# A change to a kernel

A Trainium2 kernel in raw Bass. Each change is traced through the code before it is run; then its result is given, and at the end why.

## The inputs

From the reference program:

~~~python
kernel_name = 'mk_seq_preln_d1_jaxref_r2_7b48f2'
_drawn_inputs = setup_inputs
def setup_inputs(seed: int=0):
    np.random.seed(seed)
    _w = jnp.asarray
    def _L0_attn_setup():
        import jax, jax.numpy as jnp
        import numpy as np
        D_MODEL = 512
        D_STATE = 128
        key = jax.random.key(seed)
        ks = jax.random.split(key, 16)
        dm, ds = (D_MODEL, D_STATE)
        def lin(kw, kb, out_f, in_f):
            bound = 1.0 / np.sqrt(in_f)
            W = jax.random.uniform(kw, (out_f, in_f), jnp.float32, -bound, bound)
            b = jax.random.uniform(kb, (out_f,), jnp.float32, -bound, bound)
            return (W, b)
        x = jax.random.normal(ks[0], (8, 1024, dm), jnp.float32)
        A = jax.random.normal(ks[1], (ds, ds), jnp.float32) * 0.05
        B_w, B_b = lin(ks[2], ks[3], ds, dm)
        C_w, C_b = lin(ks[4], ks[5], dm, ds)
        D_w, D_b = lin(ks[6], ks[7], dm, dm)
        s_w1, s_b1 = lin(ks[8], ks[9], dm // 2, dm)
        s_w2, s_b2 = lin(ks[10], ks[11], ds, dm // 2)
        g_w, g_b = lin(ks[12], ks[13], dm, dm)
        return {'x': x, 'A': A, 'B_w': B_w, 'B_b': B_b, 'C_w': C_w, 'C_b': C_b, 'D_w': D_w, 'D_b': D_b, 's_w1': s_w1, 's_b1': s_b1, 's_w2': s_w2, 's_b2': s_b2, 'g_w': g_w, 'g_b': g_b}
    _L0_attn_in = _L0_attn_setup()
    def _L0_ffn_setup():
        import jax, jax.numpy as jnp
        import numpy as np
        B, S, H, E = (2, 4096, 512, 8)
        SCALE = 0.5
        key = jax.random.key(seed)
        k1, k2 = jax.random.split(key)
        x = jax.random.normal(k1, (B, S, H), dtype=jnp.float32)
        gate_w = jax.random.normal(k2, (E, H), dtype=jnp.float32) * 0.02
        coeff = SCALE * (1.0 + 0.05 * jnp.arange(E, dtype=jnp.float32))
        expert_w = coeff[:, None, None] * jnp.eye(H, dtype=jnp.float32)
        return {'x': x, 'gate_w': gate_w, 'expert_w': expert_w}
    _L0_ffn_in = _L0_ffn_setup()
    _d = {'L0_attn_x': _L0_attn_in['x'], 'L0_attn_A': _L0_attn_in['A'], 'L0_attn_B_w': _L0_attn_in['B_w'], 'L0_attn_B_b': _L0_attn_in['B_b'], 'L0_attn_C_w': _L0_attn_in['C_w'], 'L0_attn_C_b': _L0_attn_in['C_b'], 'L0_attn_D_w': _L0_attn_in['D_w'], 'L0_attn_D_b': _L0_attn_in['D_b'], 'L0_attn_s_w1': _L0_attn_in['s_w1'], 'L0_attn_s_b1': _L0_attn_in['s_b1'], 'L0_attn_s_w2': _L0_attn_in['s_w2'], 'L0_attn_s_b2': _L0_attn_in['s_b2'], 'L0_attn_g_w': _L0_attn_in['g_w'], 'L0_attn_g_b': _L0_attn_in['g_b'], 'L0_ffn_gate_w': _L0_ffn_in['gate_w'], 'L0_ffn_expert_w': _L0_ffn_in['expert_w']}
    _x0 = _d['L0_attn_x']
    _d['L0_attn_x'] = jax.random.normal(jax.random.fold_in(jax.random.key(seed), 1), (2, 4096, 512), dtype=_x0.dtype)
    del _x0
    return _d
def setup_inputs(seed=0):
    import zlib
    import numpy as np
    out = dict(_drawn_inputs(seed))
    spreads = {}
    factors = {'L0_attn_B_b': 8.0,
     'L0_attn_D_b': 4.368,
     'L0_attn_s_w1': 6.165,
     'L0_attn_s_b1': 46.174,
     'L0_attn_s_w2': 6.0,
     'L0_attn_s_b2': 64.0,
     'L0_attn_g_b': 8.0}
    for name, (base, spread) in spreads.items():
        noise = np.random.default_rng([zlib.crc32(name.encode()), seed]).standard_normal(out[name].shape)
        drawn = base * np.exp(spread * noise) if base else spread * noise
        out[name] = jnp.asarray(drawn.astype(out[name].dtype))
    for name, factor in factors.items():
        out[name] = (out[name] * factor).astype(out[name].dtype)
    return out
~~~

## The kernel

This version passes the check below. Parts that the changes do not touch are left out, as marked.

~~~python
import concourse.bass as bass
from concourse import mybir
from contextlib import ExitStack
def preln_ssm_moe_kernel(nc, x, A, B_w, B_b, C_w, C_b, D_w, D_b, s_w1, s_b1, s_w2, s_b2, g_w, g_b,
                         gate_w, expert_w, out):
    f32, f32r, bf16, i32 = mybir.dt.float32, mybir.dt.float32r, mybir.dt.bfloat16, mybir.dt.int32
    ALU, ACT, AX = mybir.AluOpType, mybir.ActivationFunctionType, mybir.AxisListType
    P = 128
    NB, S, D = x.shape
    NS = A.shape[0]
    DH = s_w1.shape[0]
    E = expert_w.shape[0]
    KD, KH = D // P, DH // P
    EPS = 1e-5
    TB = 512
    SB = TB // NB
    NT = TB // P
    NBLK = NB * S // TB
    LASTB = NBLK - 1
    J = 4
    CH = SB // J
    CW = CH * NB
    EC = (CH + 1) * NB
    KIN = J.bit_length() - 1
    LEVELS = [2 ** i for i in range(CH.bit_length())]
    NSTEP = 1 + KIN + len(LEVELS)
    POWERS = list(range(1, J + 1)) + [J * o for o in LEVELS[1:]]
    RW = D + 4
    MEAN, RSTD, TID = D, D + 1, D + 2
    REG = NB * S + P
    DUMMY = E * REG
    SLOTS = NB * S // P + E - 1
    OOB = NB * S
    RING = 3
    M = 4
    FULL = SLOTS // M
    EARLY = ((NBLK - 2) * TB // P - (E - 1)) // M
    FIRST = EARLY * M
    SC_RANK, SC_COUNT, SC_TURN = 2 * NT * E, 4 * NT * E, 2 * P
    x_t = [x[n].rearrange("(b t p) d -> b p t d", t=SB // P, p=P) for n in range(NB)]
    out_rows = out.rearrange("n s d -> (n s) d")
    routed = nc.dram_tensor("routed_rows", (DUMMY + P, RW), f32, kind="Internal").ap()
    def wait(eng, sem, value):
        if not isinstance(value, int) or value > 0:
            eng.wait_ge(sem, value)
    with ExitStack() as keep:
        def psum(name):
            return keep.enter_context(nc.psum_tensor(name, [P, 512], f32))
        def sem(name):
            return keep.enter_context(nc.semaphore(name))
        def kb(name, shape, dt=f32):
            return keep.enter_context(nc.sbuf_tensor(name, shape, dt))
        Y = [psum(f"y{i}") for i in range(NT)]
        G, TP, SA, SC = psum("gates"), psum("turned"), psum("scan"), psum("scores")
        XT_BANKS = [SA, TP, SC, G]
        raw = kb("raw_weights", [P, RING, KD, D])
        ident = kb("ident", [P, P])
        tri, ones = kb("strictly_before", [P, P], bf16), kb("ones", [P, P], bf16)
# ... lines 59 to 73 left out
        rs1, mhalf = kb("ln1_rstd", [P, NT]), kb("minus_half", [P, NT])
# ... lines 75 to 85 left out
        upto, before, shift = kb("taken_upto", [1, E]), kb("taken_before", [1, E]), kb("taken_shift", [1, E])
# ... lines 87 to 94 left out
        with ExitStack() as main:
            def sb(name, shape, dt=f32):
                return main.enter_context(nc.sbuf_tensor(name, shape, dt))
# ... lines 98 to 102 left out
            AT = pair("A_powers", [P, len(POWERS), NS])
# ... lines 104 to 108 left out
            silu = sb("silu", [P, KH, TB])
# ... lines 110 to 114 left out
        with ExitStack() as later:
            We = [later.enter_context(nc.sbuf_tensor("expert" + h, [P, E, KD, D], f32r)) for h in ("_hi", "_lo")]
        z2 = z[:].rearrange("p j c n -> p (j c n)")
        powT, powP = xn2[:].rearrange("p t d -> p (t d)"), gate[:].rearrange("p t d -> p (t d)")
        bias_c = gbias[0]
        raw_C, raw_A, raw_gate = silu[:, 0, :], silu[:, 1, 0:NS], z2[0:E, :]
        S_ = {}
        for name in ("bias_loaded cols_loaded aux_loaded xin_loaded consts_made consts2_made pad_made ident_made "
                     "bias_sum w_turned w_hi w_lo pow_psum pow_copied pow_hi pow_lo "
                     "stats1 mv1_ready ve1_ready rstd1_ready xn_ready xT_psum xT_hi xT_lo "
                     "s1_psum s1_sig silu_ready silu_hi silu_lo bt_psum s2_psum sel_ready "
                     "scan_psum scan_sum scan_hi scan_lo down_psum h_sum h_hi h_lo carry_ready "
                     "g_psum g_sum gate_ready bias_gated biased y_psum yg_ready x1_ready "
                     "stats2 mv2_ready ve2_ready rstd2_ready mean_copied xn2_ready x2T_psum x2T_hi x2T_lo "
                     "scoresT_psum scoresT_ready scores_psum scores_ready top_ready hit_ready cand_ready best_ready bounded_ready onehot_ready "
                     "rank_psum pos_ready picked_ready run_ready destf_ready dest_ready ids_ready ends_ready pad_sent "
                     "expert_turned expert_hi expert_full expert_lo expert_lo_pool table_step slot_iota_made expert_table row_table "
                     "slot_norm slot_turned slot_hi slot_lo slot_psum slot_base slot_ids slot_result").split():
            S_[name] = sem(name)
        raw_loaded = [sem(f"raw_loaded{r}") for r in range(RING)]
# ... lines 135 to 143 left out
        def by_block(bank):
            return bank[:].rearrange("p (k t) -> p k t", k=KD)
        def token_order(t):
            return t[:].rearrange("p (n c j) -> p j c n", n=NB, j=J)
        JOBS = []
        for k in range(KD):
            JOBS.append((0, [(raw[:, 0, f, k * P:(k + 1) * P], f * P, P) for f in range(KH)], DH,
                         [h[:, k, :] for h in s1T]))
        JOBS.append((0, [(raw[:, 0, 2, k * P:(k + 1) * P], k * NS, P) for k in range(KD)], KD * NS,
                     [h[:].rearrange("p k n -> p (k n)") for h in BwT]))
        JOBS.append((0, [(raw[:, 0, 3, k * P:(k + 1) * P], k * NS, P) for k in range(KH)], KH * NS,
                     [h[:].rearrange("p k n -> p (k n)") for h in s2T]))
        for r, w in ((1, DwT), (2, GwT)):
            for k in range(KD):
                JOBS.append((r, [(raw[:, r, f, k * P:(k + 1) * P], f * P, P) for f in range(KD)], D,
                             [h[:, k, :] for h in w]))
        JOBS.append((None, [(raw_C[:, f * P:(f + 1) * P], f * P, P) for f in range(KD)], D, [h[:] for h in CwT]))
        JOBS.append((None, [(raw_gate[:, k * P:(k + 1) * P], k * E, E) for k in range(KD)], KD * E,
                     [gateT[:, :, h, :] for h in range(2)]))
        RAW_NEED = [48, 16, 16]
        PREP_BANKS = Y + [G, TP, SA]
        def job_view(j):
            _, _, n, dst = JOBS[j]
            bank = PREP_BANKS[j % len(PREP_BANKS)][:, 0:n]
            return bank.rearrange("p (k e) -> p k e", e=E) if len(dst[0].shape) == 3 else bank
        PK = [1] + [2 ** i for i in range(1, POWERS[-1].bit_length() - 1)]
        def tslot(k):
            i = POWERS.index(k)
            return powT[:, i * NS:(i + 1) * NS]
        def pslot(k):
            i = PK.index(k)
            return raw_A if k == 1 else powP[:, i * NS:(i + 1) * NS]
        ROUNDS = [[("T", 1, 0, 0)], [("T", 2, 1, 1), ("P", 2, 1, 1)],
                  [("T", 3, 1, 2), ("T", 4, 2, 2), ("P", 4, 2, 2)]]
        for k in PK[2:]:
            ROUNDS.append([("T", 2 * k, k, k)] + ([("P", 2 * k, k, k)] if 2 * k in PK else []))
        PREP = []
        for n in range(max(len(JOBS), len(ROUNDS))):
            PREP += [("job", n)] * (n < len(JOBS)) + [("pow", n)] * (n < len(ROUNDS))
        EBANKS = [G] + Y
        NE = E * KD
        NEB = len(EBANKS)
        E_STEPS = [10, 13, 17, 22, 28]
# ... lines 187 to 199 left out
        def _(sp):
            def load_x(b):
                wait(sp, S_["xn_ready"], NT * b)
                for n in range(NB):
                    sp.dma_start(xin[:, 2 * n:2 * n + 2, :], x_t[n][b] if isinstance(b, int)
                                 else x_t[n][bass.ds(b, 1)].rearrange("o p t d -> p (o t) d")
                                 ).then_inc(S_["xin_loaded"], 16)
            def load_residual(b, q, turn):
                wait(sp, rows_sent[q], 16 * NT * turn)
                for n in range(NB):
                    sp.dma_start(xrow[q][:, 2 * n:2 * n + 2, 0:D], x_t[n][b] if isinstance(b, int)
                                 else x_t[n][bass.ds(b, 1)].rearrange("o p t d -> p (o t) d")
                                 ).then_inc(xres_loaded[q], 16)
            sp.dma_start(raw[:, 0, 0:KH], s_w1.rearrange("(f p) d -> p f d", p=P)).then_inc(raw_loaded[0], 16)
            sp.dma_start(raw[:, 0, 2], B_w).then_inc(raw_loaded[0], 16)
            sp.dma_start(raw[:, 0, 3, 0:DH], s_w2).then_inc(raw_loaded[0], 16)
            load_x(0)
            sp.dma_start(raw[:, 1], D_w.rearrange("(f p) d -> p f d", p=P)).then_inc(raw_loaded[1], 16)
            sp.dma_start(raw[:, 2], g_w.rearrange("(f p) d -> p f d", p=P)).then_inc(raw_loaded[2], 16)
            load_residual(0, 0, 0)
            load_x(1)
            load_residual(1, 1, 0)
            load_x(2)
            sp.wait_ge(S_["pad_made"], 1)
            sp.dma_start(routed[DUMMY:DUMMY + P, :], padrow[:]).then_inc(S_["pad_sent"], 16)
            sp.wait_ge(S_["w_turned"], len(JOBS))
# ... lines 226 to 259 left out
                load_slot(s, s % M)
        @block.gpsimd
        def _(pool):
            made = [nc.gpsimd.memset(ident[:], 0.0), nc.gpsimd.memset(tri[:], 1.0),
                    nc.gpsimd.memset(ones[:], 1.0), nc.gpsimd.memset(mhalf[:], -0.5),
                    nc.gpsimd.memset(padrow[:], 0.0),
                    nc.gpsimd.memset(xrow[0][:, :, D:RW], 0.0), nc.gpsimd.memset(xrow[1][:, :, D:RW], 0.0),
                    nc.gpsimd.memset(ends[:, 0:NB], 0.0),
# ... lines 268 to 285 left out
            def rstd1(b):
                counted_waits(pool, (S_["mv1_ready"], b + 1))
                nc.gpsimd.tensor_scalar(ve1[:], mv1[:, :, 1], EPS, None, ALU.add).then_inc(S_["ve1_ready"], 1)
                pool.wait_ge(S_["ve1_ready"], b + 1)
                wait(pool, S_["xn_ready"], NT * b)
                nc.gpsimd.tensor_tensor(rs1[:], ve1[:], mhalf[:], ALU.pow).then_inc(S_["rstd1_ready"], 1)
# ... lines 292 to 306 left out
            def scatter(b, q):
                counted_waits(pool, (S_["dest_ready"], b + 1), (S_["rstd2_ready"], b + 1),
                              (S_["mean_copied"], b + 1), (S_["ids_ready"], b + 3))
                for i in range(NT):
                    nc.gpsimd.indirect_dma_start(
                        out=routed, out_offset=bass.IndirectOffsetOnAxis(ap=dest[q][:, i:i + 1], axis=0),
                        in_=xrow[q][:, i, :], in_offset=None).then_inc(rows_sent[q], 16)
            def bias(b, q, turn, i):
                if i == 0:
                    pool.wait_ge(xres_loaded[q], 16 * NB * (turn + 1))
                pool.wait_ge(S_["gate_ready"], NT * b + i + 1)
                wait(pool, S_["biased"], NT * b + i - 1)
                nc.gpsimd.tensor_tensor(gbias[i % 2][:], gate[:, i, :], bias_y[:], ALU.mult
                                        ).then_inc(S_["bias_gated"], 1)
                pool.wait_ge(S_["bias_gated"], NT * b + i + 1)
                nc.gpsimd.tensor_tensor(xrow[q][:, i, 0:D], xrow[q][:, i, 0:D], gbias[i % 2][:], ALU.add
                                        ).then_inc(S_["biased"], 1)
# ... lines 324 to 330 left out
                    scatter(b - 2, q)
                for i in range(NT):
                    bias(b, q, turn, i)
            pool.wait_ge(S_["bias_sum"], 1)
            rstd1(0)
            for b in range(3):
                body(b, b % 2, b // 2)
# ... lines 338 to 378 left out
            for m in range(M):
                pool.wait_ge(out_sent[m], 16 * len(range(m, SLOTS, M)))
        @block.scalar
        def _(act):
            act.dma_start(raw_A, A).then_inc(S_["aux_loaded"], 16)
            act.dma_start(bias_y[:], D_b.partition_broadcast(P)).then_inc(S_["bias_loaded"], 16)
            act.dma_start(bias_g[:], g_b.partition_broadcast(P)).then_inc(S_["bias_loaded"], 16)
            act.dma_start(bias_c[:], C_b.partition_broadcast(P)).then_inc(S_["bias_loaded"], 16)
            act.dma_start(raw_C.rearrange("p (f s) -> p f s", f=KD), C_w.rearrange("(f p) s -> p f s", p=P)
                          ).then_inc(S_["aux_loaded"], 16)
            act.dma_start(raw_gate, gate_w).then_inc(S_["aux_loaded"], 16)
            for m in range(KH):
                act.dma_start(b1[:, m:m + 1], s_b1[m * P:(m + 1) * P].unsqueeze(1)).then_inc(S_["cols_loaded"], 16)
            act.dma_start(b2[:], s_b2.unsqueeze(1)).then_inc(S_["cols_loaded"], 16)
            act.dma_start(bB[:], B_b.unsqueeze(1)).then_inc(S_["cols_loaded"], 16)
            copied = 0
            for what, n in PREP:
                if what == "pow":
                    act.wait_ge(S_["pow_psum"], n + 1)
                    for i, (side, k, _, _) in enumerate(ROUNDS[n]):
                        nc.scalar.activation(tslot(k) if side == "T" else pslot(k), SC[:, i * NS:(i + 1) * NS],
                                             ACT.Copy).then_inc(S_["pow_copied"], 1)
                    copied += len(ROUNDS[n])
                else:
                    act.wait_ge(S_["w_turned"], n + 1)
                    nc.scalar.activation(JOBS[n][3][0], job_view(n), ACT.Copy).then_inc(S_["w_hi"], 1)
            act.wait_ge(S_["pow_copied"], copied)
            nc.scalar.activation(AT[0][:].rearrange("p k s -> p (k s)"), powT[:, 0:len(POWERS) * NS],
                                 ACT.Copy).then_inc(S_["pow_hi"], 1)
            act.wait_ge(S_["cols_loaded"], 16 * (KH + 2))
            def tail_hi(b, i):
                act.wait_ge(S_["x2T_psum"], NT * b + i + 1)
                nc.scalar.activation(x2T[0][:, :, i % 2 * P:(i % 2 + 1) * P], by_block(turn_bank(b, i)), ACT.Copy
                                     ).then_inc(S_["x2T_hi"], 1)
# ... lines 413 to 418 left out
            def body(b):
                tail = not (isinstance(b, int) and b == 0)
                for i in range(NT):
                    act.wait_ge(S_["xT_psum"], NT * b + i + 1)
                    nc.scalar.activation(xT[0][:, :, i * P:(i + 1) * P], by_block(XT_BANKS[i]), ACT.Copy
                                         ).then_inc(S_["xT_hi"], 1)
                for m in range(KH):
                    act.wait_ge(S_["s1_psum"], KH * b + m + 1)
                    wait(act, S_["silu_lo"], KH * (b - 1) + m + 1)
                    nc.scalar.activation(silu[:, m, :], (TP, G)[m][:], ACT.Sigmoid, bias=b1[:, m:m + 1]
                                         ).then_inc(S_["s1_sig"], 1)
                    act.wait_ge(S_["silu_ready"], KH * b + m + 1)
                    nc.scalar.activation(sT[0][:, m, :], silu[:, m, :], ACT.Copy).then_inc(S_["silu_hi"], 1)
                act.wait_ge(S_["s2_psum"], b + 1)
                nc.scalar.activation(sel[:], SC[:], ACT.Sigmoid, bias=b2[:]).then_inc(S_["sel_ready"], 1)
                if tail:
                    tail_hi(b - 1, 0)
# ... lines 436 to 482 left out
        def _(dve):
            def ln1_stats(b, i):
                if i == 0:
                    dve.wait_ge(S_["xin_loaded"], 16 * NB * (b + 1))
                nc.vector.bn_stats(st1[:, i, :], xin[:, i, :]).then_inc(S_["stats1"], 1)
            def ln1_mv(b):
                counted_waits(dve, (S_["stats1"], NT * (b + 1)), (S_["rstd1_ready"], b))
                for i in range(NT):
                    ins = nc.vector.bn_aggr(mv1[:, i, :], st1[:, i, :])
                ins.then_inc(S_["mv1_ready"], 1)
            def normalise1(b, first=0, end=NT):
                dve.wait_ge(S_["rstd1_ready"], b + 1)
                dve.wait_ge(S_["mv1_ready"], b + 1)
                wait(dve, S_["xT_psum"], NT * b)
                for i in range(first, end):
                    nc.vector.tensor_scalar(xn[:, i, :], xin[:, i, :], mv1[:, i, 0:1], rs1[:, i:i + 1],
                                            ALU.subtract, ALU.mult).then_inc(S_["xn_ready"], 1)
            dve.wait_ge(S_["bias_loaded"], 48)
            nc.vector.tensor_tensor(bias_y[:], bias_y[:], bias_c[:], ALU.add).then_inc(S_["bias_sum"], 1)
            for i in range(NT):
                ln1_stats(0, i)
            ln1_mv(0)
            for j, (_, _, _, dst) in enumerate(JOBS):
                dve.wait_ge(S_["w_hi"], j + 1)
                nc.vector.tensor_tensor(dst[1], job_view(j), dst[0].bitcast(f32), ALU.subtract).then_inc(S_["w_lo"], 1)
                if j == len(JOBS) // 2:
                    normalise1(0)
            dve.wait_ge(S_["pow_hi"], 1)
            nc.vector.tensor_tensor(AT[1][:].rearrange("p k s -> p (k s)"), powT[:, 0:len(POWERS) * NS],
                                    AT[0][:].rearrange("p k s -> p (k s)").bitcast(f32),
                                    ALU.subtract).then_inc(S_["pow_lo"], 1)
            def split(hi, lo, src, n):
                dve.wait_ge(S_["scan_sum"], n)
                nc.vector.tensor_copy(hi, src).then_inc(S_["scan_hi"], 1)
                dve.wait_ge(S_["scan_hi"], n)
                nc.vector.tensor_tensor(lo, src, hi.bitcast(f32), ALU.subtract).then_inc(S_["scan_lo"], 1)
# ... lines 519 to 546 left out
            def ln2_stats(b, q, i):
                dve.wait_ge(S_["x1_ready"], NT * b + i + 1)
                nc.vector.bn_stats(st2[:, i, :], xrow[q][:, i, 0:D]).then_inc(S_["stats2"], 1)
            def ln2_mv(b):
                counted_waits(dve, (S_["stats2"], NT * (b + 1)), (S_["rstd2_ready"], b), (S_["mean_copied"], b))
                for i in range(NT):
                    ins = nc.vector.bn_aggr(mv2[:, i, :], st2[:, i, :])
                ins.then_inc(S_["mv2_ready"], 1)
# ... lines 555 to 562 left out
            def tail_lo(b, i):
                dve.wait_ge(S_["x2T_hi"], NT * b + i + 1)
                hi, lo = [h[:, :, i % 2 * P:(i % 2 + 1) * P] for h in x2T]
                nc.vector.tensor_tensor(lo, by_block(turn_bank(b, i)), hi.bitcast(f32), ALU.subtract
                                        ).then_inc(S_["x2T_lo"], 1)
# ... lines 568 to 572 left out
                nc.vector.tensor_reduce(top[:], scores[:], AX.X, ALU.max).then_inc(S_["top_ready"], 1)
# ... lines 574 to 580 left out
                nc.vector.tensor_reduce(best[:], cand[:], AX.X, ALU.min).then_inc(S_["best_ready"], 1)
# ... lines 582 to 603 left out
            def then(ins):
                steps[0] += 1
                ins.then_inc(S_["table_step"], 1)
                dve.wait_ge(S_["table_step"], steps[0])
            def list_tiles(round_up):
                then(nc.vector.scalar_tensor_tensor(count[:], e_iota[0:1, 0, :], -float(REG), run[0:1, :],
                                                    ALU.mult, ALU.add))
                then(nc.vector.tensor_scalar(tiles_i[:], count[:], float(round_up), None, ALU.add))
                then(nc.vector.tensor_scalar(tiles_s[:], tiles_i[:], P.bit_length() - 1, None, ALU.arith_shift_right))
                then(nc.vector.tensor_copy(tiles_f[:], tiles_s[:]))
                then(nc.vector.tensor_tensor(tiles_f[:], tiles_f[:], taken[:, 0:E], ALU.subtract))
                then(nc.vector.tensor_tensor_scan(cum[:], tiles_f[:], zeros[:], 0.0, ALU.add, ALU.add))
                then(nc.vector.tensor_tensor(shift[:], taken[:, 1:], taken[:, 0:E], ALU.subtract))
                then(nc.vector.tensor_tensor(shift[:], shift[:], tiles_f[:], ALU.subtract))
                then(nc.vector.tensor_scalar(gap[:], shift[:], float(P), float(REG), ALU.mult, ALU.add))
            def slot_experts(first, n):
# ... lines 620 to 635 left out
            def take_first():
                then(nc.vector.tensor_scalar(upto[:], cum[:], float(FIRST), None, ALU.min))
                then(nc.vector.tensor_tensor(before[:], cum[:], tiles_f[:], ALU.subtract))
                then(nc.vector.tensor_scalar(before[:], before[:], float(FIRST), None, ALU.min))
                then(nc.vector.tensor_tensor(taken[:, 0:E], upto[:], before[:], ALU.subtract))
            def body(b, q, turn):
# ... lines 642 to 648 left out
                                            ).then_inc(S_["xT_lo"], 1)
                if tail:
                    gated(old)
                if ahead:
                    ln1_stats(b + 1, 0)
                    ln1_stats(b + 1, 1)
                for m in range(KH):
                    dve.wait_ge(S_["s1_sig"], KH * b + m + 1)
                    nc.vector.scalar_tensor_tensor(silu[:, m, :], (TP, G)[m][:], b1[:, m:m + 1], silu[:, m, :],
                                                   ALU.add, ALU.mult).then_inc(S_["silu_ready"], 1)
                    if tail:
                        ln2_stats(old, oldq, 2 * m)
                    dve.wait_ge(S_["silu_hi"], KH * b + m + 1)
                    nc.vector.tensor_tensor(sT[1][:, m, :], silu[:, m, :], sT[0][:, m, :].bitcast(f32),
                                            ALU.subtract).then_inc(S_["silu_lo"], 1)
                    if tail:
                        ln2_stats(old, oldq, 2 * m + 1)
                if tail:
                    ln2_mv(old)
                if ahead:
                    ln1_stats(b + 1, 2)
                    ln1_stats(b + 1, 3)
                    ln1_mv(b + 1)
# ... lines 672 to 699 left out
                    normalise1(b + 1, 0, 1)
                else:
                    list_tiles(0)
                over(b, 3)
                if tail:
                    tail_lo(old, 3)
                over(b, 4)
# ... lines 707 to 789 left out
            for s in range(1, 2 * M):
                slot(s, s % M, s // M)
                if s == 1:
                    take_first()
                elif s == 2:
                    list_tiles(P - 1)
                elif s == 4:
                    slot_experts(FIRST, SLOTS - FIRST)
                elif s == 6:
                    slot_rows(FIRST, SLOTS - FIRST)
# ... lines 800 to 806 left out
        def _(pe):
            def mm3(dst, left, right, first=True, last=True):
                nc.tensor.matmul(dst, left[0], right[0], start=first, stop=False)
                nc.tensor.matmul(dst, left[0], right[1], start=False, stop=False)
                return nc.tensor.matmul(dst, left[1], right[0], start=False, stop=last)
            pe.wait_ge(S_["ident_made"], 1)
            pe.wait_ge(S_["aux_loaded"], 48)
            copied = 0
            for what, n in PREP:
                if what == "pow":
                    wait(pe, S_["pow_copied"], copied)
                    for i, (side, k, a, m) in enumerate(ROUNDS[n]):
                        dst = SC[:, i * NS:(i + 1) * NS]
                        if a == 0:
                            ins = nc.tensor.transpose(dst, raw_A, ident[:])
                        elif side == "T":
                            ins = nc.tensor.matmul(dst, pslot(a), tslot(m), start=True, stop=True)
                        else:
                            ins = nc.tensor.matmul(dst, tslot(a), pslot(m), start=True, stop=True)
                    ins.then_inc(S_["pow_psum"], 1)
                    copied += len(ROUNDS[n])
                else:
                    r, turns, _, _ = JOBS[n]
                    if r is not None:
                        pe.wait_ge(raw_loaded[r], RAW_NEED[r])
                    if n >= len(PREP_BANKS):
                        pe.wait_ge(S_["w_lo"], n + 1 - len(PREP_BANKS))
                    for src, at, rows_in in turns:
                        ins = nc.tensor.transpose(PREP_BANKS[n % len(PREP_BANKS)][:, at:at + rows_in], src,
                                                  ident[0:rows_in, 0:rows_in])
                    ins.then_inc(S_["w_turned"], 1)
            pe.wait_ge(S_["w_lo"], len(JOBS))
            pe.wait_ge(S_["pow_copied"], copied)
            pe.wait_ge(S_["consts2_made"], 4)
            def dense(dst, i, w, part, closed):
                for k in (0, 1) if part == 0 else (2, 3):
                    ins = mm3(dst[:], [h[:, k, i * P:(i + 1) * P] for h in xT], [h[:, k, :] for h in w],
                              first=(k == 0), last=closed and k == KD - 1)
                return ins
# ... lines 846 to 851 left out
            def y_dense(b, i, part):
                if part == 0:
                    wait(pe, S_["yg_ready"], NT * (b - 1) + i + 1)
                dense(Y[i], i, DwT, part, False)
            def y_state(b):
                pe.wait_ge(S_["h_lo"], b + 1)
                for i in range(NT):
                    mm3(Y[i][:], [h[:, i * P:(i + 1) * P] for h in hT], [h[:] for h in CwT], first=False
                        ).then_inc(S_["y_psum"], 1)
# ... lines 861 to 915 left out
            def body(b):
# ... lines 917 to 924 left out
                    ins.then_inc(S_["xT_psum"], 1)
                if tail:
                    y_state(b - 1)
                pe.wait_ge(S_["xT_lo"], NT * b + 2)
                for m in range(KH):
                    pe.wait_ge(S_["xT_hi"], NT * (b + 1))
                    for k in range(KD):
# ... lines 932 to 936 left out
                        ins = nc.tensor.matmul((TP, G)[m][:], s1T[0][:, k, m * P:(m + 1) * P], xT[1][:, k, :],
                                               start=False, stop=(k == KD - 1))
                    ins.then_inc(S_["s1_psum"], 1)
                for k in range(KD):
                    ins = mm3(SA[:], [h[:, k, :] for h in BwT], [h[:, k, :] for h in xT],
                              first=(k == 0), last=(k == KD - 1))
                ins.then_inc(S_["bt_psum"], 1)
                y_dense(b, 0, 0)
                y_dense(b, 0, 1)
                pe.wait_ge(S_["silu_lo"], KH * (b + 1))
                for m in range(KH):
                    ins = mm3(SC[:], [h[:, m, :] for h in s2T], [h[:, m, :] for h in sT],
# ... lines 949 to 1063 left out
_INS = ["x", "A", "B_w", "B_b", "C_w", "C_b", "D_w", "D_b", "s_w1", "s_b1", "s_w2", "s_b2", "g_w", "g_b"]
_NAMES = ["L0_attn_" + n for n in _INS] + ["L0_ffn_gate_w", "L0_ffn_expert_w"]
def kernel(**inputs):
# ... lines 1067 to 1071 left out
    for name in _NAMES:
        a = np.ascontiguousarray(inputs[name])
        arrays[name] = a
        args.append(nc.dram_tensor(name, a.shape, mybir.dt.from_np(a.dtype), kind="ExternalInput").ap())
    shape = arrays["L0_attn_x"].shape
    args.append(nc.dram_tensor("out", shape, mybir.dt.float32, kind="ExternalOutput").ap())
# ... lines 1078 to 1081 left out
~~~

## The check

Each version is built for the chip and then run in the instruction-level simulator with its race detector on. The run must end, and the outputs must be finite and agree with the reference within bounds. A version can fail by a data race, a semaphore race, a deadlock, NaN or inf, wrong values, a read of memory that it has not written, or a refusal by the build. The simulator fills memory that was never written with NaN and refuses most reads of bytes that still belong to an earlier tile.

## Change 1, to the kernel above

~~~diff
--- before.py
+++ after.py
@@ -117,16 +117,16 @@
         z2 = z[:].rearrange("p j c n -> p (j c n)")
         powT, powP = xn2[:].rearrange("p t d -> p (t d)"), gate[:].rearrange("p t d -> p (t d)")
         bias_c = gbias[0]
-        raw_C, raw_A, raw_gate = silu[:, 0, :], silu[:, 1, 0:NS], z2[0:E, :]
+        raw_C, raw_A, raw_gate = powT[:, 10 * NS:10 * NS + D], powT[:, 14 * NS:15 * NS], powP[0:E, 8 * NS:8 * NS + D]
         S_ = {}
-        for name in ("bias_loaded cols_loaded aux_loaded xin_loaded consts_made consts2_made pad_made ident_made "
+        for name in ("bias_loaded cols_loaded A_loaded s1_loaded aux_loaded xin_loaded consts_made consts2_made pad_made ident_made "
                      "bias_sum w_turned w_hi w_lo pow_psum pow_copied pow_hi pow_lo "
                      "stats1 mv1_ready ve1_ready rstd1_ready xn_ready xT_psum xT_hi xT_lo "
                      "s1_psum s1_sig silu_ready silu_hi silu_lo bt_psum s2_psum sel_ready "
                      "scan_psum scan_sum scan_hi scan_lo down_psum h_sum h_hi h_lo carry_ready "
                      "g_psum g_sum gate_ready bias_gated biased y_psum yg_ready x1_ready "
                      "stats2 mv2_ready ve2_ready rstd2_ready mean_copied xn2_ready x2T_psum x2T_hi x2T_lo "
-                     "scoresT_psum scoresT_ready scores_psum scores_ready top_ready hit_ready cand_ready best_ready bounded_ready onehot_ready "
+                     "scoresT_psum scoresT_ready scores_psum scores_ready top_ready sig_warm hit_ready cand_ready best_ready bounded_ready onehot_ready "
                      "rank_psum pos_ready picked_ready run_ready destf_ready dest_ready ids_ready ends_ready pad_sent "
                      "expert_turned expert_hi expert_full expert_lo expert_lo_pool table_step slot_iota_made expert_table row_table "
                      "slot_norm slot_turned slot_hi slot_lo slot_psum slot_base slot_ids slot_result").split():
@@ -147,23 +147,25 @@
             return t[:].rearrange("p (n c j) -> p j c n", n=NB, j=J)
         JOBS = []
         for k in range(KD):
-            JOBS.append((0, [(raw[:, 0, f, k * P:(k + 1) * P], f * P, P) for f in range(KH)], DH,
+            JOBS.append(([(raw[:, 0, f, k * P:(k + 1) * P], f * P, P) for f in range(KH)], DH,
                          [h[:, k, :] for h in s1T]))
-        JOBS.append((0, [(raw[:, 0, 2, k * P:(k + 1) * P], k * NS, P) for k in range(KD)], KD * NS,
+        JOBS.append(([(raw[:, 0, 2, k * P:(k + 1) * P], k * NS, P) for k in range(KD)], KD * NS,
                      [h[:].rearrange("p k n -> p (k n)") for h in BwT]))
-        JOBS.append((0, [(raw[:, 0, 3, k * P:(k + 1) * P], k * NS, P) for k in range(KH)], KH * NS,
+        JOBS.append(([(raw[:, 0, 3, k * P:(k + 1) * P], k * NS, P) for k in range(KH)], KH * NS,
                      [h[:].rearrange("p k n -> p (k n)") for h in s2T]))
         for r, w in ((1, DwT), (2, GwT)):
             for k in range(KD):
-                JOBS.append((r, [(raw[:, r, f, k * P:(k + 1) * P], f * P, P) for f in range(KD)], D,
+                JOBS.append(([(raw[:, r, f, k * P:(k + 1) * P], f * P, P) for f in range(KD)], D,
                              [h[:, k, :] for h in w]))
-        JOBS.append((None, [(raw_C[:, f * P:(f + 1) * P], f * P, P) for f in range(KD)], D, [h[:] for h in CwT]))
-        JOBS.append((None, [(raw_gate[:, k * P:(k + 1) * P], k * E, E) for k in range(KD)], KD * E,
+        JOBS.append(([(raw_C[:, f * P:(f + 1) * P], f * P, P) for f in range(KD)], D, [h[:] for h in CwT]))
+        JOBS.append(([(raw_gate[:, k * P:(k + 1) * P], k * E, E) for k in range(KD)], KD * E,
                      [gateT[:, :, h, :] for h in range(2)]))
-        RAW_NEED = [48, 16, 16]
-        PREP_BANKS = Y + [G, TP, SA]
+        RAW_NEED = [32, 16, 16]
+        PREP_BANKS, POW_BANK = Y[:NT - 1], Y[NT - 1]
+        JOB_LOAD = ([(S_["s1_loaded"], 16)] * KD + [(raw_loaded[0], RAW_NEED[0])] * 2
+                    + [(raw_loaded[r], RAW_NEED[r]) for r in (1, 2) for _ in range(KD)] + [(S_["aux_loaded"], 32)] * 2)
         def job_view(j):
-            _, _, n, dst = JOBS[j]
+            _, n, dst = JOBS[j]
             bank = PREP_BANKS[j % len(PREP_BANKS)][:, 0:n]
             return bank.rearrange("p (k e) -> p k e", e=E) if len(dst[0].shape) == 3 else bank
         PK = [1] + [2 ** i for i in range(1, POWERS[-1].bit_length() - 1)]
@@ -177,9 +179,12 @@
                   [("T", 3, 1, 2), ("T", 4, 2, 2), ("P", 4, 2, 2)]]
         for k in PK[2:]:
             ROUNDS.append([("T", 2 * k, k, k)] + ([("P", 2 * k, k, k)] if 2 * k in PK else []))
-        PREP = []
-        for n in range(max(len(JOBS), len(ROUNDS))):
-            PREP += [("job", n)] * (n < len(JOBS)) + [("pow", n)] * (n < len(ROUNDS))
+        COPIED = [sum(len(done) for done in ROUNDS[:n]) for n in range(len(ROUNDS) + 1)]
+        STAGES = [[("job", 0), ("pow", 0), ("job", 1), ("pow", 1), ("job", 2), ("pow", 2), ("job", 3), ("pow", 3),
+                   ("job", 4), ("pow", 4), ("job", 5)]]
+        for j in range(6, len(JOBS), 3):
+            STAGES.append([("job", n) for n in range(j, min(j + 3, len(JOBS)))]
+                          + [("pow", n) for n in (len(STAGES) + 4,) if n < len(ROUNDS)])
         EBANKS = [G] + Y
         NE = E * KD
         NEB = len(EBANKS)
@@ -210,12 +215,21 @@
                     sp.dma_start(xrow[q][:, 2 * n:2 * n + 2, 0:D], x_t[n][b] if isinstance(b, int)
                                  else x_t[n][bass.ds(b, 1)].rearrange("o p t d -> p (o t) d")
                                  ).then_inc(xres_loaded[q], 16)
-            sp.dma_start(raw[:, 0, 0:KH], s_w1.rearrange("(f p) d -> p f d", p=P)).then_inc(raw_loaded[0], 16)
+            sp.dma_start(raw[:, 0, 0:KH], s_w1.rearrange("(f p) d -> p f d", p=P)).then_inc(S_["s1_loaded"], 16)
+            load_x(0)
             sp.dma_start(raw[:, 0, 2], B_w).then_inc(raw_loaded[0], 16)
             sp.dma_start(raw[:, 0, 3, 0:DH], s_w2).then_inc(raw_loaded[0], 16)
-            load_x(0)
+            for m in range(KH):
+                sp.dma_start(b1[:, m:m + 1], s_b1[m * P:(m + 1) * P].unsqueeze(1)).then_inc(S_["cols_loaded"], 16)
+            sp.dma_start(b2[:], s_b2.unsqueeze(1)).then_inc(S_["cols_loaded"], 16)
+            sp.dma_start(bB[:], B_b.unsqueeze(1)).then_inc(S_["cols_loaded"], 16)
             sp.dma_start(raw[:, 1], D_w.rearrange("(f p) d -> p f d", p=P)).then_inc(raw_loaded[1], 16)
             sp.dma_start(raw[:, 2], g_w.rearrange("(f p) d -> p f d", p=P)).then_inc(raw_loaded[2], 16)
+            sp.dma_start(raw_C.rearrange("p (f s) -> p f s", f=KD), C_w.rearrange("(f p) s -> p f s", p=P)
+                         ).then_inc(S_["aux_loaded"], 16)
+            sp.dma_start(raw_gate, gate_w).then_inc(S_["aux_loaded"], 16)
+            for row, b in ((bias_y, D_b), (bias_c, C_b), (bias_g, g_b)):
+                sp.dma_start(row[:], b.partition_broadcast(P)).then_inc(S_["bias_loaded"], 16)
             load_residual(0, 0, 0)
             load_x(1)
             load_residual(1, 1, 0)
@@ -260,8 +274,8 @@
                 load_slot(s, s % M)
         @block.gpsimd
         def _(pool):
-            made = [nc.gpsimd.memset(ident[:], 0.0), nc.gpsimd.memset(tri[:], 1.0),
-                    nc.gpsimd.memset(ones[:], 1.0), nc.gpsimd.memset(mhalf[:], -0.5),
+            made = [nc.gpsimd.memset(mhalf[:], -0.5), nc.gpsimd.memset(ident[:], 0.0),
+                    nc.gpsimd.memset(tri[:], 1.0), nc.gpsimd.memset(ones[:], 1.0),
                     nc.gpsimd.memset(padrow[:], 0.0),
                     nc.gpsimd.memset(xrow[0][:, :, D:RW], 0.0), nc.gpsimd.memset(xrow[1][:, :, D:RW], 0.0),
                     nc.gpsimd.memset(ends[:, 0:NB], 0.0),
@@ -314,6 +328,8 @@
             def bias(b, q, turn, i):
                 if i == 0:
                     pool.wait_ge(xres_loaded[q], 16 * NB * (turn + 1))
+                if i == 0 and isinstance(b, int) and b == 0:
+                    pool.wait_ge(S_["bias_sum"], 1)
                 pool.wait_ge(S_["gate_ready"], NT * b + i + 1)
                 wait(pool, S_["biased"], NT * b + i - 1)
                 nc.gpsimd.tensor_tensor(gbias[i % 2][:], gate[:, i, :], bias_y[:], ALU.mult
@@ -331,7 +347,6 @@
                     scatter(b - 2, q)
                 for i in range(NT):
                     bias(b, q, turn, i)
-            pool.wait_ge(S_["bias_sum"], 1)
             rstd1(0)
             for b in range(3):
                 body(b, b % 2, b // 2)
@@ -380,31 +395,25 @@
                 pool.wait_ge(out_sent[m], 16 * len(range(m, SLOTS, M)))
         @block.scalar
         def _(act):
-            act.dma_start(raw_A, A).then_inc(S_["aux_loaded"], 16)
-            act.dma_start(bias_y[:], D_b.partition_broadcast(P)).then_inc(S_["bias_loaded"], 16)
-            act.dma_start(bias_g[:], g_b.partition_broadcast(P)).then_inc(S_["bias_loaded"], 16)
-            act.dma_start(bias_c[:], C_b.partition_broadcast(P)).then_inc(S_["bias_loaded"], 16)
-            act.dma_start(raw_C.rearrange("p (f s) -> p f s", f=KD), C_w.rearrange("(f p) s -> p f s", p=P)
-                          ).then_inc(S_["aux_loaded"], 16)
-            act.dma_start(raw_gate, gate_w).then_inc(S_["aux_loaded"], 16)
-            for m in range(KH):
-                act.dma_start(b1[:, m:m + 1], s_b1[m * P:(m + 1) * P].unsqueeze(1)).then_inc(S_["cols_loaded"], 16)
-            act.dma_start(b2[:], s_b2.unsqueeze(1)).then_inc(S_["cols_loaded"], 16)
-            act.dma_start(bB[:], B_b.unsqueeze(1)).then_inc(S_["cols_loaded"], 16)
-            copied = 0
-            for what, n in PREP:
-                if what == "pow":
-                    act.wait_ge(S_["pow_psum"], n + 1)
-                    for i, (side, k, _, _) in enumerate(ROUNDS[n]):
-                        nc.scalar.activation(tslot(k) if side == "T" else pslot(k), SC[:, i * NS:(i + 1) * NS],
-                                             ACT.Copy).then_inc(S_["pow_copied"], 1)
-                    copied += len(ROUNDS[n])
-                else:
-                    act.wait_ge(S_["w_turned"], n + 1)
-                    nc.scalar.activation(JOBS[n][3][0], job_view(n), ACT.Copy).then_inc(S_["w_hi"], 1)
-            act.wait_ge(S_["pow_copied"], copied)
-            nc.scalar.activation(AT[0][:].rearrange("p k s -> p (k s)"), powT[:, 0:len(POWERS) * NS],
-                                 ACT.Copy).then_inc(S_["pow_hi"], 1)
+            act.dma_start(raw_A, A).then_inc(S_["A_loaded"], 16)
+            act.wait_ge(S_["consts_made"], 1)
+            nc.scalar.activation(sel[:, 0:1], mhalf[:, 0:1], ACT.Sigmoid).then_inc(S_["sig_warm"], 1)
+            def prep(stage):
+                for what, n in STAGES[stage]:
+                    if what == "pow":
+                        act.wait_ge(S_["pow_psum"], n + 1)
+                        for i, (side, k, _, _) in enumerate(ROUNDS[n]):
+                            nc.scalar.activation(tslot(k) if side == "T" else pslot(k),
+                                                 POW_BANK[:, i * NS:(i + 1) * NS], ACT.Copy
+                                                 ).then_inc(S_["pow_copied"], 1)
+                    else:
+                        act.wait_ge(S_["w_turned"], n + 1)
+                        nc.scalar.activation(JOBS[n][2][0], job_view(n), ACT.Copy).then_inc(S_["w_hi"], 1)
+            def powers_hi():
+                act.wait_ge(S_["pow_copied"], COPIED[-1])
+                nc.scalar.activation(AT[0][:].rearrange("p k s -> p (k s)"), powT[:, 0:len(POWERS) * NS],
+                                     ACT.Copy).then_inc(S_["pow_hi"], 1)
+            prep(0)
             act.wait_ge(S_["cols_loaded"], 16 * (KH + 2))
             def tail_hi(b, i):
                 act.wait_ge(S_["x2T_psum"], NT * b + i + 1)
@@ -422,13 +431,20 @@
                     act.wait_ge(S_["xT_psum"], NT * b + i + 1)
                     nc.scalar.activation(xT[0][:, :, i * P:(i + 1) * P], by_block(XT_BANKS[i]), ACT.Copy
                                          ).then_inc(S_["xT_hi"], 1)
+                if not tail:
+                    prep(1)
                 for m in range(KH):
                     act.wait_ge(S_["s1_psum"], KH * b + m + 1)
                     wait(act, S_["silu_lo"], KH * (b - 1) + m + 1)
                     nc.scalar.activation(silu[:, m, :], (TP, G)[m][:], ACT.Sigmoid, bias=b1[:, m:m + 1]
                                          ).then_inc(S_["s1_sig"], 1)
+                    if not tail:
+                        prep(2 + m)
                     act.wait_ge(S_["silu_ready"], KH * b + m + 1)
                     nc.scalar.activation(sT[0][:, m, :], silu[:, m, :], ACT.Copy).then_inc(S_["silu_hi"], 1)
+                if not tail:
+                    prep(2 + KH)
+                    powers_hi()
                 act.wait_ge(S_["s2_psum"], b + 1)
                 nc.scalar.activation(sel[:], SC[:], ACT.Sigmoid, bias=b2[:]).then_inc(S_["sel_ready"], 1)
                 if tail:
@@ -497,20 +513,22 @@
                 for i in range(first, end):
                     nc.vector.tensor_scalar(xn[:, i, :], xin[:, i, :], mv1[:, i, 0:1], rs1[:, i:i + 1],
                                             ALU.subtract, ALU.mult).then_inc(S_["xn_ready"], 1)
-            dve.wait_ge(S_["bias_loaded"], 48)
-            nc.vector.tensor_tensor(bias_y[:], bias_y[:], bias_c[:], ALU.add).then_inc(S_["bias_sum"], 1)
-            for i in range(NT):
-                ln1_stats(0, i)
-            ln1_mv(0)
-            for j, (_, _, _, dst) in enumerate(JOBS):
-                dve.wait_ge(S_["w_hi"], j + 1)
-                nc.vector.tensor_tensor(dst[1], job_view(j), dst[0].bitcast(f32), ALU.subtract).then_inc(S_["w_lo"], 1)
-                if j == len(JOBS) // 2:
-                    normalise1(0)
-            dve.wait_ge(S_["pow_hi"], 1)
-            nc.vector.tensor_tensor(AT[1][:].rearrange("p k s -> p (k s)"), powT[:, 0:len(POWERS) * NS],
-                                    AT[0][:].rearrange("p k s -> p (k s)").bitcast(f32),
-                                    ALU.subtract).then_inc(S_["pow_lo"], 1)
+            def prep(stage):
+                for n in [n for what, n in STAGES[stage] if what == "job"]:
+                    if n == 3:
+                        for i in range(NT):
+                            ln1_stats(0, i)
+                        ln1_mv(0)
+                    dve.wait_ge(S_["w_hi"], n + 1)
+                    hi, lo = JOBS[n][2]
+                    nc.vector.tensor_tensor(lo, job_view(n), hi.bitcast(f32), ALU.subtract).then_inc(S_["w_lo"], 1)
+            def powers_lo():
+                dve.wait_ge(S_["pow_hi"], 1)
+                nc.vector.tensor_tensor(AT[1][:].rearrange("p k s -> p (k s)"), powT[:, 0:len(POWERS) * NS],
+                                        AT[0][:].rearrange("p k s -> p (k s)").bitcast(f32),
+                                        ALU.subtract).then_inc(S_["pow_lo"], 1)
+            prep(0)
+            normalise1(0)
             def split(hi, lo, src, n):
                 dve.wait_ge(S_["scan_sum"], n)
                 nc.vector.tensor_copy(hi, src).then_inc(S_["scan_hi"], 1)
@@ -613,6 +631,7 @@
                 then(nc.vector.tensor_copy(tiles_f[:], tiles_s[:]))
                 then(nc.vector.tensor_tensor(tiles_f[:], tiles_f[:], taken[:, 0:E], ALU.subtract))
                 then(nc.vector.tensor_tensor_scan(cum[:], tiles_f[:], zeros[:], 0.0, ALU.add, ALU.add))
+            def list_gaps():
                 then(nc.vector.tensor_tensor(shift[:], taken[:, 1:], taken[:, 0:E], ALU.subtract))
                 then(nc.vector.tensor_tensor(shift[:], shift[:], tiles_f[:], ALU.subtract))
                 then(nc.vector.tensor_scalar(gap[:], shift[:], float(P), float(REG), ALU.mult, ALU.add))
@@ -649,7 +668,11 @@
                                             ).then_inc(S_["xT_lo"], 1)
                 if tail:
                     gated(old)
-                if ahead:
+                else:
+                    prep(1)
+                    dve.wait_ge(S_["bias_loaded"], 48)
+                    nc.vector.tensor_tensor(bias_y[:], bias_y[:], bias_c[:], ALU.add).then_inc(S_["bias_sum"], 1)
+                if ahead and tail:
                     ln1_stats(b + 1, 0)
                     ln1_stats(b + 1, 1)
                 for m in range(KH):
@@ -658,6 +681,8 @@
                                                    ALU.add, ALU.mult).then_inc(S_["silu_ready"], 1)
                     if tail:
                         ln2_stats(old, oldq, 2 * m)
+                    else:
+                        prep(2 + m)
                     dve.wait_ge(S_["silu_hi"], KH * b + m + 1)
                     nc.vector.tensor_tensor(sT[1][:, m, :], silu[:, m, :], sT[0][:, m, :].bitcast(f32),
                                             ALU.subtract).then_inc(S_["silu_lo"], 1)
@@ -665,6 +690,12 @@
                         ln2_stats(old, oldq, 2 * m + 1)
                 if tail:
                     ln2_mv(old)
+                else:
+                    prep(2 + KH)
+                    powers_lo()
+                if ahead and not tail:
+                    ln1_stats(b + 1, 0)
+                    ln1_stats(b + 1, 1)
                 if ahead:
                     ln1_stats(b + 1, 2)
                     ln1_stats(b + 1, 3)
@@ -700,6 +731,7 @@
                     normalise1(b + 1, 0, 1)
                 else:
                     list_tiles(0)
+                    list_gaps()
                 over(b, 3)
                 if tail:
                     tail_lo(old, 3)
@@ -793,6 +825,8 @@
                     take_first()
                 elif s == 2:
                     list_tiles(P - 1)
+                elif s == 3:
+                    list_gaps()
                 elif s == 4:
                     slot_experts(FIRST, SLOTS - FIRST)
                 elif s == 6:
@@ -810,33 +844,29 @@
                 nc.tensor.matmul(dst, left[0], right[1], start=False, stop=False)
                 return nc.tensor.matmul(dst, left[1], right[0], start=False, stop=last)
             pe.wait_ge(S_["ident_made"], 1)
-            pe.wait_ge(S_["aux_loaded"], 48)
-            copied = 0
-            for what, n in PREP:
-                if what == "pow":
-                    wait(pe, S_["pow_copied"], copied)
-                    for i, (side, k, a, m) in enumerate(ROUNDS[n]):
-                        dst = SC[:, i * NS:(i + 1) * NS]
-                        if a == 0:
-                            ins = nc.tensor.transpose(dst, raw_A, ident[:])
-                        elif side == "T":
-                            ins = nc.tensor.matmul(dst, pslot(a), tslot(m), start=True, stop=True)
-                        else:
-                            ins = nc.tensor.matmul(dst, tslot(a), pslot(m), start=True, stop=True)
-                    ins.then_inc(S_["pow_psum"], 1)
-                    copied += len(ROUNDS[n])
-                else:
-                    r, turns, _, _ = JOBS[n]
-                    if r is not None:
-                        pe.wait_ge(raw_loaded[r], RAW_NEED[r])
-                    if n >= len(PREP_BANKS):
-                        pe.wait_ge(S_["w_lo"], n + 1 - len(PREP_BANKS))
-                    for src, at, rows_in in turns:
-                        ins = nc.tensor.transpose(PREP_BANKS[n % len(PREP_BANKS)][:, at:at + rows_in], src,
-                                                  ident[0:rows_in, 0:rows_in])
-                    ins.then_inc(S_["w_turned"], 1)
-            pe.wait_ge(S_["w_lo"], len(JOBS))
-            pe.wait_ge(S_["pow_copied"], copied)
+            pe.wait_ge(S_["A_loaded"], 16)
+            def prep(stage):
+                for what, n in STAGES[stage]:
+                    if what == "pow":
+                        wait(pe, S_["pow_copied"], COPIED[n])
+                        for i, (side, k, a, m) in enumerate(ROUNDS[n]):
+                            dst = POW_BANK[:, i * NS:(i + 1) * NS]
+                            if a == 0:
+                                ins = nc.tensor.transpose(dst, raw_A, ident[:])
+                            elif side == "T":
+                                ins = nc.tensor.matmul(dst, pslot(a), tslot(m), start=True, stop=True)
+                            else:
+                                ins = nc.tensor.matmul(dst, tslot(a), pslot(m), start=True, stop=True)
+                        ins.then_inc(S_["pow_psum"], 1)
+                    else:
+                        pe.wait_ge(*JOB_LOAD[n])
+                        if n >= len(PREP_BANKS):
+                            pe.wait_ge(S_["w_lo"], n + 1 - len(PREP_BANKS))
+                        for src, at, rows_in in JOBS[n][0]:
+                            ins = nc.tensor.transpose(PREP_BANKS[n % len(PREP_BANKS)][:, at:at + rows_in], src,
+                                                      ident[0:rows_in, 0:rows_in])
+                        ins.then_inc(S_["w_turned"], 1)
+            prep(0)
             pe.wait_ge(S_["consts2_made"], 4)
             def dense(dst, i, w, part, closed):
                 for k in (0, 1) if part == 0 else (2, 3):
@@ -925,6 +955,9 @@
                     ins.then_inc(S_["xT_psum"], 1)
                 if tail:
                     y_state(b - 1)
+                else:
+                    prep(1)
+                    pe.wait_ge(S_["w_lo"], KD + 2)
                 pe.wait_ge(S_["xT_lo"], NT * b + 2)
                 for m in range(KH):
                     pe.wait_ge(S_["xT_hi"], NT * (b + 1))
@@ -937,10 +970,16 @@
                         ins = nc.tensor.matmul((TP, G)[m][:], s1T[0][:, k, m * P:(m + 1) * P], xT[1][:, k, :],
                                                start=False, stop=(k == KD - 1))
                     ins.then_inc(S_["s1_psum"], 1)
+                    if not tail:
+                        prep(2 + m)
                 for k in range(KD):
                     ins = mm3(SA[:], [h[:, k, :] for h in BwT], [h[:, k, :] for h in xT],
                               first=(k == 0), last=(k == KD - 1))
                 ins.then_inc(S_["bt_psum"], 1)
+                if not tail:
+                    prep(2 + KH)
+                    pe.wait_ge(S_["w_lo"], len(JOBS))
+                    pe.wait_ge(S_["pow_copied"], COPIED[-1])
                 y_dense(b, 0, 0)
                 y_dense(b, 0, 1)
                 pe.wait_ge(S_["silu_lo"], KH * (b + 1))
~~~

### Trace

**Step 1. The hunks in order.**
- Aliases: `raw_C`, `raw_A` move from `silu` to `powT` (`xn2`), and `raw_gate` from `z` to `powP` (`gate`). New semaphores are `A_loaded`, `s1_loaded`, `sig_warm`.
- `JOBS` tuples lose `r`. `RAW_NEED[0]` becomes 32, `PREP_BANKS` Y0..Y2, `POW_BANK` Y3. `JOB_LOAD`, `COPIED`, `STAGES` are new.
- SP takes over the column, C, gate and bias loads.
- Pool: `mhalf` is filled first; the `bias_sum` wait moves into `bias`.
- ACT: one DMA, a warm-up Sigmoid into `sel[:, 0:1]`, staged `prep`, `powers_hi`.
- DVE: staged `prep`, `powers_lo`, later bias sum, `ln1_stats` moved in block 0, `list_gaps` split off.
- PE: staged `prep` with waits in `body(0)`.

**Step 2. Sizes.** KD=4, KH=2, NT=4, E=8. POWERS is 1,2,3,4,8,...,256, so 10 entries; T slots fill `powT` columns 0..1279. `raw_C` takes 1280..1791 and `raw_A` 1792..1919. PK is 1,2,...,128, 8 entries, so P slots end at column 1023; `raw_gate` takes 1024..1535 on partitions 0..7. No alias overlaps another. `gate[:, i, :]` for four i gives 2048 columns. The allocation of `xn2` is left out; its `p t d` form fits the same shape.

**Step 3. Stage lists.** There are 16 jobs: 0..3 s1, 4 B, 5 s2, 6..9 D, 10..13 g, 14 C, 15 gate. ROUNDS has 3+6=9. Stage 0 holds jobs 0..5 and pow 0..4. The loop j=6,9,12,15 appends with `len(STAGES)` 1,2,3,4: jobs 6-8 with pow 5, 9-11 with pow 6, 12-14 with pow 7, 15 with pow 8. Calls `prep(0)`, `prep(1)`, `prep(2 + m)`, `prep(2 + KH)` cover 0..4 once on each engine. `COPIED` is 0,1,3,6,8,10,12,14,16,17. Everything runs once.

**Step 4. Do the loads match their waits?** `s1_loaded` gets 16 from one DMA. `raw_loaded[0]` gets 32 from B_w and s_w2, matching 32. Rings 1 and 2 get 16 each, `aux_loaded` 32 from C and gate, `cols_loaded` 64 = `16 * (KH + 2)`, `bias_loaded` 48, `A_loaded` 16. Each wait takes the full total of its semaphore so far, so mixed partial completions cannot satisfy it. That respects the Trainium skill's warning that an intermediate DMA count says nothing about landed bytes. Expert loads into `raw` follow SP's `w_turned` wait for 16; their counts are left out, and whether they use `RAW_NEED` is unseen.

**Step 5. Can PE overwrite a preparation bank too soon?** Job 3 writes Y0 after `w_lo` 1, job 6 after 4, job 15 after 13: always `n + 1 - 3`. DVE issues `w_lo` only after `w_hi`, so both readers are finished. Pow round 2 writes three 128-column pieces of Y3 after `pow_copied` 3; round 8 waits 16. One bank holds 512 columns. Closed by `wait(pe, S_["pow_copied"], COPIED[n])`.

**Step 6. Block 0 banks.** The xT transposes use SA, TP, SC, G, which no preparation touches now, so losing the total waits before `body(0)` leaves no conflict there. The s1 matmuls need jobs 0..3; `pe.wait_ge(S_["w_lo"], KD + 2)` is 6 and also covers B and s2. `y_dense(b, 0, 0)` writes Y0 after `w_lo` 16 and `pow_copied` 17, which finish every read of Y0..Y3. The remaining bank guards inside the m loop are partly left out and unchanged.

**Step 7. Could the interleaving deadlock?** Stage 0: PE job 3 needs `w_lo` 1, and DVE does jobs 0..2 before stopping for `xin_loaded` 32. `load_x(0)` is second on SP and waits for nothing. `normalise1(0)` needs Pool's `rstd1(0)`, which needs `mv1_ready` 1 and no longer waits on the bias.
Stage 1: ACT has finished four `xT_hi`; PE job 8 needs `w_lo` 6, already given.
m=0: PE emits `s1_psum` 1 and then jobs 9..11 with `w_lo` 7..9. ACT issues the sigmoid before `prep(2)`. DVE issues `silu_ready` before `prep(2)`. Neither `silu_ready` nor `s1_sig` waits on a later item.
m=1: PE job 12 needs `w_lo` 10 from DVE's stage 2, and job 14 needs `w_lo` 12, which DVE's own stage 3 supplies.
Last: PE job 15 needs 13. DVE reaches `prep(4)` after `silu_hi` 2, which ACT gives after its stage 3. Pow 8 needs 16 copies, also from stage 3. ACT then gives 17 and `pow_hi`. No cycle.

**Step 8. SP blocking.** All loads used by preparation and the bias sum are issued before `load_x(1)`, whose wait is `xn_ready` 4. That follows `prep(0)`, whose inputs are issued earlier. `load_x(2)` waits 8, reached later in block 0. Closed.

**Step 9. Late powers.** The old order finished `pow_lo` before the body. Could PE read `AT[1]` before `powers_lo`? Scan matmul code is left out. The printed `split` is on DVE, after `powers_lo` in program order, and the scan operands come from `scan_hi`/`scan_lo`. VectorE is strict FIFO per the Trainium skill, so a wait on those covers it. C is covered by `w_lo` 16.

**Step 10. Alias lifetimes.** Is `gate` overwritten under PE? Its gates need GwT, hence the 16-job wait; PE's earlier reads of `raw_gate` and pslot(128) are behind `w_turned` 16 and `pow_psum` 9, both waited on by ACT. `xn2` belongs to a tail, from block 1 on. By then ACT and DVE have read `powT`, and job 14 is behind `w_hi` 15. `silu` and `z` carry no raw data any longer.

**Step 11. Bias.** `bias_c` is `gbias[0]`. Pool first writes it in `bias(0, ...)`, i=0, now after `pool.wait_ge(S_["bias_sum"], 1)`. DVE's sum follows DMAs, xT work and preparation jobs 0 to 8, none of which waits on Pool's `bias`, so Pool is not stuck. DVE's wait for 48 also covers `bias_g` for later DVE work. b1 is read by DVE after `s1_sig`, which follows ACT's `cols_loaded` wait.

**Step 12. Warm-up.** ACT reads `mhalf[:, 0:1]` after `consts_made` 1. The increments are in left-out lines; `mhalf` is now the first memset, so either a per-memset count or one at the end covers it. The output is fp32-like SBUF scratch, fully rewritten by ACT after `s2_psum`. Finite input -0.5 gives a finite result. Nobody waits on `sig_warm`, which is harmless. Whether omitted Pool code indexes `made` by position is unseen.

**Step 13. DVE stats and gaps.** `ln1_stats(1, 0..1)` still precede stats 2, 3 and `ln1_mv(1)`. In the last block `list_gaps` follows `list_tiles(0)` directly. In the tail: `take_first` at s=1, tiles at s=2, gaps at s=3, `slot_experts` at 4, `slot_rows` at 6. `taken` and `tiles_f` stay unchanged in printed lines between, and each `then` waits on its own step. An omitted caller of `list_tiles` is not visible.

**Step 14. Weighing.** No printed line yields a fault. The riskiest new access is PE's first y matmul into Y0..Y3 after staged preparation, closed by `pe.wait_ge(S_["w_lo"], len(JOBS))` and the `COPIED[-1]` wait. Remaining doubt lies in left-out lines: the `consts_made` increments, expert load counts and the scan's waits. The forecast is a pass.

Verdict before the run: it passes the check (chance of passing: 86 in 100).

### Result

The version passed the check.

## Why change 1 passed

A near version failed with a data race:

~~~text
RaceCondition: Single-core race (core 0)
READ(minus_half) without proper synchronization with prior op WRITE(minus_half) which is Pool instruction #8, but this READ is only synchronized with Pool instructions through #5.
Prior Instruction I-578 :  PL Memset out=[dt.float32@minus_half_set:[[4, 128], [1, 4]]] mode=Const constant=3204448256  update:S[consts_made]++1
Current Instruction I-1245 : ACT Activation wait:S[consts_made]>=1 out=[dt.float32@select_set:[[512, 128], [1, 1]]] in=[dt.float32@minus_half_set:[[4, 128], [1, 1]], 0, 1, 0] func=ActivationFunctionType.Sigmoid  update:S[sig_warm]++1
~~~

From that version to this one:

~~~diff
--- before.py
+++ after.py
@@ -275,6 +275,6 @@
         @block.gpsimd
         def _(pool):
-            made = [nc.gpsimd.memset(ident[:], 0.0), nc.gpsimd.memset(tri[:], 1.0),
-                    nc.gpsimd.memset(ones[:], 1.0), nc.gpsimd.memset(mhalf[:], -0.5),
+            made = [nc.gpsimd.memset(mhalf[:], -0.5), nc.gpsimd.memset(ident[:], 0.0),
+                    nc.gpsimd.memset(tri[:], 1.0), nc.gpsimd.memset(ones[:], 1.0),
                     nc.gpsimd.memset(padrow[:], 0.0),
                     nc.gpsimd.memset(xrow[0][:, :, D:RW], 0.0), nc.gpsimd.memset(xrow[1][:, :, D:RW], 0.0),
~~~

The easiest place to break was ACT's new warm-up read. Its only guard is `act.wait_ge(S_["consts_made"], 1)`, followed by `nc.scalar.activation(sel[:, 0:1], mhalf[:, 0:1], ACT.Sigmoid)`. The value 1 proves completion of Pool's first constant fill only, so `mhalf` must be that fill. It is: `made = [nc.gpsimd.memset(mhalf[:], -0.5), ...`.

In the near version the list began `ident`, `tri`, `ones`, `mhalf`. The message shows the `mhalf` memset carrying its own `update:S[consts_made]++1`. It names that write as Pool instruction #8 and says the read is synchronized only through #5. Three places separate #5 from #8, matching `ident` first and `mhalf` fourth. The wait value is the same in both versions; only the list order differs.

The rule comes from the message and the code: a counted wait on one engine's compute increments covers that engine's compute through the instruction whose increment is needed to reach the count, and nothing that it issues later. The kernel before change 1 has no such warm-up, so no printed ACT line read `mhalf` there.

The staged preparation holds too. Before the y matmuls PE waits for `w_lo` at `len(JOBS)`, 16, and `pow_copied` at `COPIED[-1]`, 17, which finish all reads of Y0 to Y3. The simulator pass says nothing about a chip; that is not run.

The trace in hindsight. The decisive step was 12: "`mhalf` is now the first memset", which makes a wait for 1 enough. The near message settles its doubt about left-out increments, since the `mhalf` memset adds one to `consts_made` itself. Step 14 ranked the y matmuls as riskiest instead, though its closing lines are right.

Step 7 is false in "job 14 needs `w_lo` 12, which DVE's own stage 3 supplies": jobs 9 to 11 in stage 2 bring `w_lo` to 12.

Steps 4, 9, 12 and 13 leaned partly on left-out lines: the expert loads, the scan's waits, `made` and callers of `list_tiles`. The pass shows no failure from them in the simulator, without printing them.

To carry over. When a change adds an early reader of a constant behind a counted wait, count which producer's increment first meets that value and check that the constant read is filled no later than that one.
